# A change to a kernel

A Trainium2 kernel in Tile for eight cores. Each change is traced through the code before it is run; then its result is given, and at the end why.

## The inputs

From the reference program:

~~~python
kernel_name = 'mk_sandwich_d1_jaxref_r4_185ccd'
_drawn_inputs = setup_float32
def setup_float32(seed: int=0):
    np.random.seed(seed)
    _w = jnp.asarray
    def _L0_attn_setup():
        import jax, jax.numpy as jnp
        import numpy as np
        EMBED = 1024
        HEADS = 16
        HEAD_DIM = EMBED // HEADS
        ROT = 64
        B, S = (1, 512)
        MASK_VAL = -1000000000.0
        def _rotate_every_two(x):
            r = jnp.stack((x[..., 1::2], x[..., ::2]), axis=-1)
            return r.reshape(x.shape)
        def _fixed_pos_embedding(seq_len, rot_dim):
            inv_freq = 1.0 / 10000.0 ** (jnp.arange(0, rot_dim, 2, dtype=jnp.float32) / rot_dim)
            t = jnp.arange(seq_len, dtype=jnp.float32)
            sinusoid = jnp.einsum('i,j->ij', t, inv_freq)
            return (jnp.sin(sinusoid), jnp.cos(sinusoid))
        def _apply_rotary(x, sin, cos):
            sin = jnp.repeat(sin[None, :, None, :], 2, axis=3)
            cos = jnp.repeat(cos[None, :, None, :], 2, axis=3)
            return x * cos + _rotate_every_two(x) * sin
        key = jax.random.key(0)
        ks = jax.random.split(key, 5)
        sc = 0.02
        return {'hidden_states': jax.random.normal(ks[0], (B, S, EMBED), jnp.float32), 'Wq': jax.random.normal(ks[1], (EMBED, EMBED), jnp.float32) * sc, 'Wk': jax.random.normal(ks[2], (EMBED, EMBED), jnp.float32) * sc, 'Wv': jax.random.normal(ks[3], (EMBED, EMBED), jnp.float32) * sc, 'Wo': jax.random.normal(ks[4], (EMBED, EMBED), jnp.float32) * sc}
    _L0_attn_in = _L0_attn_setup()
    def _L0_ffn_setup():
        import jax, jax.numpy as jnp
        import numpy as np
        ALPHA = 32
        R = 16
        SCALING = ALPHA / R
        key = jax.random.key(0)
        k1, k2, k3, k4 = jax.random.split(key, 4)
        B_, S, D = (4, 512, 1024)
        H, r, O = (8, R, 1024)
        x = jax.random.normal(k1, (B_, S, D), dtype=jnp.float32)
        A = jax.random.normal(k2, (H, r, D), dtype=jnp.float32) * 0.02
        Bm = jax.random.normal(k3, (H, O, r), dtype=jnp.float32) * 0.02
        Wr = jax.random.normal(k4, (H, D), dtype=jnp.float32) * 0.02
        br = jnp.zeros((H,), dtype=jnp.float32)
        return {'x': x, 'A': A, 'B': Bm, 'Wr': Wr, 'br': br}
    _L0_ffn_in = _L0_ffn_setup()
    _d = {'L0_attn_hidden_states': _L0_attn_in['hidden_states'], 'L0_attn_Wq': _L0_attn_in['Wq'], 'L0_attn_Wk': _L0_attn_in['Wk'], 'L0_attn_Wv': _L0_attn_in['Wv'], 'L0_attn_Wo': _L0_attn_in['Wo'], 'L0_ffn_A': _L0_ffn_in['A'], 'L0_ffn_B': _L0_ffn_in['B'], 'L0_ffn_Wr': _L0_ffn_in['Wr'], 'L0_ffn_br': _L0_ffn_in['br']}
    _x0 = _d['L0_attn_hidden_states']
    _d['L0_attn_hidden_states'] = jax.random.normal(jax.random.fold_in(jax.random.key(0), 1), (4, 512, 1024), dtype=_x0.dtype)
    del _x0
    return _d
def setup_float32(seed=0):
    import zlib
    import numpy as np
    out = dict(_drawn_inputs(seed))
    spreads = {'L0_ffn_br': (0.0, 0.1)}
    factors = {}
    for name, (base, spread) in spreads.items():
        noise = np.random.default_rng([zlib.crc32(name.encode()), seed]).standard_normal(out[name].shape)
        drawn = base * np.exp(spread * noise) if base else spread * noise
        out[name] = jnp.asarray(drawn.astype(out[name].dtype))
    for name, factor in factors.items():
        out[name] = (out[name] * factor).astype(out[name].dtype)
    return out
def setup_inputs():
    return {k: jnp.asarray(v).astype(jnp.bfloat16) for k, v in setup_float32(0).items()}
~~~

## The kernel

This version passes the check below.

~~~python
import numpy as np
import ml_dtypes
from concourse import bass, mybir
from concourse.libnrt import (
    PhysicalAddress,
    get_dma_mask_from_physical,
    logical_to_physical_core_id,
)
ACT = mybir.ActivationFunctionType
OP = mybir.AluOpType
AX = mybir.AxisListType
ET = mybir.EngineType
BF = mybir.dt.bfloat16
F32 = mybir.dt.float32
EPS = 1e-5
NEG = -1.0e30
def input_shard_spec():
    return {
        "L0_attn_hidden_states": (("core_a", "core_b"), None, None),
        "L0_attn_Wq": (None, "hbm"),
        "L0_attn_Wk": (None, "hbm"),
        "L0_attn_Wv": (None, "hbm"),
    }
def _rope_table():
    inv = (1.0 / 10000.0 ** (np.arange(0, 64, 2, dtype=np.float32) / 64)).astype(np.float32)
    ang = np.arange(512, dtype=np.float32)[:, None] * inv[None, :]
    s, c = np.sin(ang), np.cos(ang)
    tab = np.zeros((128, 512), np.float32)
    for p in range(128):
        i = (p % 64) // 2
        tab[p] = (c[:, i] + s[:, i]) if p % 2 == 0 else (c[:, i] - s[:, i])
    return 0.25 * tab
def _consts():
    eye = np.eye(128, dtype=np.float32)
    basis = np.zeros((128, 128), np.float32)
    for i in range(0, 128, 2):
        basis[i, i] = basis[i, i + 1] = basis[i + 1, i] = 1.0
        basis[i + 1, i + 1] = -1.0
    r = np.arange(64)
    half = np.where(r[None, :] <= r[:, None], 0.0, NEG)
    lhs0, lhs1 = np.zeros((64, 128)), np.zeros((64, 128))
    lhs0[r, r] = 1.0
    lhs1[r[:63], 64 + r[:63]] = 1.0
    lhs1[63, 0:64] = 1.0
    rhs1 = half.copy()
    rhs1[63] = NEG
    low = np.tile(np.concatenate([lhs0, lhs1, half, rhs1], axis=1), (2, 1))
    return np.concatenate([eye, basis, low], axis=1).astype(ml_dtypes.bfloat16)
def _perm():
    eye = np.eye(128, dtype=np.float32)
    return np.concatenate([eye, np.roll(eye, 64, axis=1)], axis=0).astype(ml_dtypes.bfloat16)
def _pair():
    q = np.arange(128)
    return np.where(q[:, None] % 64 == q[None, :] % 64, 0.5, 0.0).astype(np.float32)
def _route(arm, rank):
    ph = logical_to_physical_core_id(arm.logical - arm.logical % 8 + rank, arm.node_id_4)
    return dict(
        pid=PhysicalAddress.from_phys(ph).pnc,
        routing_id=arm.pa.rid,
        dma_engine_mask=get_dma_mask_from_physical(arm.pa.phys, ph),
    )
def _engines(arm, src, dst):
    base = arm.logical - arm.logical % 8
    ps = logical_to_physical_core_id(base + src, arm.node_id_4)
    pd = logical_to_physical_core_id(base + dst, arm.node_id_4)
    return bin(get_dma_mask_from_physical(ps, pd)).count("1")
def kernel(tc, ins, outs):
    nc = tc.nc
    out = outs[0].ap().flatten_outer_dims()
    consts_d = nc.inline_tensor(_consts())
    rope_d = nc.inline_tensor(_rope_table())
    perm_d = nc.inline_tensor(_perm())
    pair_d = nc.inline_tensor(_pair())
    drams = dict(consts=consts_d, rope=rope_d, perm=perm_d, pair=pair_d)
    with (
        tc.sbuf_pool(name="w", bufs=1) as w,
        tc.sbuf_pool(name="wk", bufs=2) as wk,
        tc.sbuf_pool(name="sm", bufs=4) as sm,
        tc.psum_pool(name="ps", bufs=1) as ps,
    ):
        arecv = [w.tile([128, 4, 64], BF, name=f"arecv{t}") for t in range(4)]
        recv = [w.tile([128, 8, 512], BF, name=f"recv{t}") for t in range(4)]
        with tc.collective(
            replica_groups=[list(range(8))],
            shared_outs=[t[:] for t in arecv + recv],
            sems=8,
        ) as cc:
            _Kernel(tc, nc, ins, out, drams, w, wk, sm, ps, arecv, recv, cc).order()
class _Kernel:
    def __init__(self, tc, nc, ins, out, drams, w, wk, sm, ps, arecv, recv, cc):
        self.tc, self.nc, self.ins, self.out, self.d = tc, nc, ins, out, drams
        self.w, self.wk, self.sm, self.ps = w, wk, sm, ps
        self.arecv, self.recv, self.cc = arecv, recv, cc
    def load(self):
        nc, w, ins = self.nc, self.w, self.ins
        x = ins["L0_attn_hidden_states"]
        pid = nc.sync.partition_id()
        h = pid % 2
        self.xt = xt = w.tile([128, 4, 1024], BF, name="xt")
        self.cst = cst = w.tile([128, 5, 128], BF, name="cst")
        self.wv = w.tile([128, 8, 512], BF, name="wv")
        self.wkk = w.tile([128, 8, 512], BF, name="wkk")
        self.wq = w.tile([128, 8, 512], BF, name="wq")
        self.wo = w.tile([128, 8, 1024], BF, name="wo")
        self.rope = w.tile([128, 512], F32, name="rope")
        self.perm = w.tile([128, 128], BF, name="perm")
        self.pair = w.tile([128, 128], F32, name="pair")
        self.xo = w.tile([128, 4, 512], BF, name="xo")
        self.bn = w.tile([128, 8, 128], BF, name="bn")
        self.an = w.tile([128, 1024], BF, name="an")
        self.wrn = w.tile([8, 1024], BF, name="wrn")
        self.brb = w.tile([128, 8], BF, name="brb")
        nc.scalar.preload_act_table_set("natural_log_exp_and_others")
        for t in range(2):
            nc.sync.dma_start(out=xt[:, t, :], in_=x[0, t * 128:(t + 1) * 128, :])
        nc.scalar.dma_start(out=cst[:], in_=self.d["consts"][:, :].rearrange("p (a c) -> p a c", a=5))
        v = ins["L0_attn_Wv"][:, :].rearrange("(k p) c -> p k c", p=128)
        for g in range(2):
            nc.sync.dma_start(out=self.wv[:, g * 4:(g + 1) * 4, :], in_=v[:, g * 4:(g + 1) * 4, :])
        for g in range(2):
            for tile, name in ((self.wkk, "L0_attn_Wk"), (self.wq, "L0_attn_Wq")):
                v = ins[name][:, :].rearrange("(k p) c -> p k c", p=128)
                nc.sync.dma_start(out=tile[:, :, g * 256:(g + 1) * 256], in_=v[:, :, g * 256:(g + 1) * 256])
            if g == 0:
                nc.sync.dma_start(out=self.rope[:], in_=self.d["rope"][:, :])
                for t in range(2, 4):
                    nc.sync.dma_start(out=xt[:, t, :], in_=x[0, t * 128:(t + 1) * 128, :])
        nc.sync.dma_start(out=self.an[:], in_=ins["L0_ffn_A"][:, :, :].rearrange("h r d -> (h r) d"))
        nc.sync.dma_start(out=self.wrn[:], in_=ins["L0_ffn_Wr"][:, :])
        nc.sync.dma_start(out=self.bn[:], in_=ins["L0_ffn_B"][:, :, :].rearrange("h (p i) r -> p h (i r)", p=128))
        nc.sync.dma_start(out=self.brb[:], in_=ins["L0_ffn_br"][:].unsqueeze(0).to_broadcast([128, 8]))
        nc.sync.dma_start(out=self.perm[:], in_=self.d["perm"][bass.ds(h * 128, 128), :])
        wod = ins["L0_attn_Wo"]
        for g in range(2):
            row = h * 512 if g == 0 else 512 - h * 512
            nc.sync.dma_start(
                out=self.wo[:, g * 4:(g + 1) * 4, :],
                in_=wod[bass.ds(row, 512), :].rearrange("(k p) c -> p k c", p=128),
            )
        nc.sync.dma_start(out=self.pair[:], in_=self.d["pair"][:, :])
        for t in range(4):
            for g in range(2):
                nc.sync.dma_start(out=self.xo[g * 64:(g + 1) * 64, t, :],
                                  in_=x[0, bass.ds(h * 64 + t * 128, 64), g * 512:(g + 1) * 512])
        self.ident, self.basis = cst[:, 0, :], cst[:, 1, :]
        self.eps = w.tile([128, 1], F32, name="eps")
        nc.gpsimd.memset(self.eps[:], EPS)
        self.leps = w.tile([128, 1], F32, name="leps")
        nc.gpsimd.memset(self.leps[:], float(np.log(EPS / 256.0)))
        self.vt = w.tile([128, 4, 512], BF, name="vt")
        self.xnT = w.tile([128, 8, 512], BF, name="xnT")
        self.kqT = w.tile([128, 4, 2, 512], BF, name="kqT")
    def bank(self, tag, shape, dt=F32, bufs=1):
        return self.ps.tile(shape, dt, name=tag, bufs=bufs)
    def wide(self, shape):
        self.turn += 1
        return self.bank("kq" if self.turn > 8 else ("kq", "y", "pp")[self.turn % 3], shape)
    def tr(self, shape):
        return self.ps.tile(shape, BF, name="tr")
    def rsqrt(self, v, scale, bias):
        nc = self.nc
        lg = self.sm.tile([128, 1], F32, name="lg")
        nc.scalar.activation(lg[:], v, ACT.Ln, bias=bias, scale=scale)
        rs = self.sm.tile([128, 1], F32, name="rs")
        nc.scalar.activation(rs[:], lg[:], ACT.Exp, scale=-0.5)
        return rs[:], lg[:]
    def ln_stats(self, t):
        nc, sm, xt = self.nc, self.sm, self.xt
        st = sm.tile([128, 2, 6], F32, name="st")
        for g in range(2):
            nc.vector.bn_stats(st[:, g, :], xt[:, t, g * 512:(g + 1) * 512])
        mv = sm.tile([128, 2], F32, name="mv")
        nc.vector.bn_aggr(mv[:], st[:])
        r, _ = self.rsqrt(mv[:, 1:2], 1.0, self.eps[:])
        xn = self.xn[t] = self.wk.tile([128, 1024], BF, name="xn", bufs=4)
        nc.vector.tensor_scalar(xn[:], xt[:, t, :], mv[:, 0:1], r, op0=OP.subtract, op1=OP.mult)
    def ln_flip(self, t):
        nc, xn = self.nc, self.xn[t]
        tr = self.tr([128, 8, 128])
        for c in range(8):
            nc.tensor.transpose(tr[:, c, :], xn[:, c * 128:(c + 1) * 128], self.ident)
        nc.vector.tensor_copy(self.xnT[:, :, t * 128:(t + 1) * 128], tr[:])
    def vproj(self, t):
        nc = self.nc
        p = self.wide([128, 512])
        for c in range(8):
            nc.tensor.matmul(p[:], self.xnT[:, c, t * 128:(t + 1) * 128], self.wv[:, c, :], start=c == 0, stop=c == 7)
        nc.scalar.copy(self.vt[:, t, :], p[:])
    def kq_mm(self, j, u):
        nc = self.nc
        p = self.wide([128, 2, 256])
        for i, wt in enumerate((self.wkk, self.wq)):
            for c in range(8):
                nc.tensor.matmul(p[:, i, :], wt[:, c, j * 128:(j + 1) * 128], self.xnT[:, c, u * 256:(u + 1) * 256],
                                 start=c == 0, stop=c == 7)
        raw = self.wk.tile([128, 2, 256], BF, name="kqraw")
        nc.scalar.copy(raw[:], p[:])
        self.kqp[j, u] = p, raw
    def kq_rot(self, j, u):
        nc = self.nc
        p, raw = self.kqp.pop((j, u))
        nc.tensor.matmul(p[:].rearrange("p a b -> p (a b)"), self.basis, raw[:].rearrange("p a b -> p (a b)"),
                         start=True, stop=True)
        nc.vector.tensor_tensor(self.kqT[:, j, :, u * 256:(u + 1) * 256], p[:],
                                self.rope[:, u * 256:(u + 1) * 256].unsqueeze(1).to_broadcast([128, 2, 256]),
                                op=OP.mult)
    def scores(self, t, j):
        nc, kqT = self.nc, self.kqT
        if j == 0:
            self.ssum[t] = self.w.tile([128, 8], F32, name=f"ssum{t}")
        nk = 128 * (t + 1)
        s = [self.bank("s", [128, 512], bufs=3) for _ in range(2)]
        for e in range(2):
            r = slice(64 * e, 64 * e + 64)
            nc.tensor.matmul(s[e][:, 0:nk], kqT[r, j, 1, t * 128:(t + 1) * 128], kqT[r, j, 0, 0:nk],
                             start=True, stop=False, skip_group_check=True)
        for half in range(2):
            for e in range(2):
                r = slice(64 * e, 64 * e + 64)
                c0 = nk - 128 + 64 * half
                nc.tensor.matmul(s[e][:, c0:c0 + 64], self.cst[r, 2 + half, :],
                                 self.cst[r, 4, half * 64:(half + 1) * 64], start=False, stop=True,
                                 skip_group_check=True)
        p = self.wk.tile([128, 2, 512], BF, name="p", bufs=3)
        for e in range(2):
            nm = self.sm.tile([128, 1], F32, name="nm")
            nc.vector.tensor_reduce(nm[:], s[e][:, 0:nk], axis=AX.X, op=OP.max, negate=True)
            nc.scalar.activation(p[:, e, 0:nk], s[e][:, 0:nk], ACT.Exp, bias=nm[:],
                                 accum_out=self.ssum[t][:, 2 * j + e:2 * j + e + 1])
        self.probs[t, j] = p
    def flip(self, t, j):
        nc = self.nc
        p = self.probs.pop((t, j))
        tr = self.tr([128, 2, 4, 128])
        for e in range(2):
            for k in range(t + 1):
                nc.tensor.transpose(tr[:, e, k, :], p[:, e, k * 128:(k + 1) * 128], self.ident)
        pT = self.wk.tile([128, 2, 4, 128], BF, name="pT", bufs=3)
        if t > 1 and j % 2:
            nc.scalar.copy(pT[:, :, 0:t + 1, :], tr[:, :, 0:t + 1, :])
        else:
            nc.vector.tensor_copy(pT[:, :, 0:t + 1, :], tr[:, :, 0:t + 1, :])
        self.flips[t, j] = pT
    def values(self, t, j):
        nc = self.nc
        if j == 0:
            self.otok[t] = self.w.tile([128, 8, 64], BF, name=f"otok{t}")
        av = self.bank("av", [128, 2, 64])
        pT = self.flips.pop((t, j))
        for e in range(2):
            hd = 2 * j + e
            for k in range(t + 1):
                nc.tensor.matmul(av[:, e, :], pT[:, e, k, :], self.vt[:, k, hd * 64:(hd + 1) * 64],
                                 start=k == 0, stop=k == t, skip_group_check=True)
        rec = self.sm.tile([128, 2, 1], F32, name="rec")
        nc.vector.reciprocal(rec[:, :, 0], self.ssum[t][:, 2 * j:2 * j + 2])
        nc.vector.tensor_tensor(self.otok[t][:, 2 * j:2 * j + 2, :], av[:], rec[:].to_broadcast([128, 2, 64]),
                                op=OP.mult)
    def attn_close(self, t):
        nc, w = self.nc, self.w
        otok = self.otok[t]
        ot = otok[:].rearrange("p h d -> p (h d)")
        p = self.ps.tile([128, 4, 128], F32, name="tr")
        for c in range(4):
            nc.tensor.matmul(p[:, c, :], ot[:, c * 128:(c + 1) * 128], self.perm[:], start=True, stop=True,
                             skip_group_check=True)
        asend = w.tile([128, 4, 64], BF, name=f"asend{t}")
        aown = w.tile([128, 4, 64], BF, name=f"aown{t}")
        nc.vector.tensor_copy(asend[:], p[:, :, 64:128])
        nc.scalar.copy(aown[:], p[:, :, 0:64])
        return asend, aown
    def wo_center(self):
        nc, w = self.nc, self.w
        sums = w.tile([128, 8], F32, name="wosum")
        nm = w.tile([128, 8], F32, name="womean")
        for c in range(8):
            junk = self.wk.tile([128, 1024], BF, name="junk")
            nc.scalar.activation(junk[:], self.wo[:, c, :], ACT.Copy, accum_out=sums[:, c:c + 1])
            nc.vector.tensor_scalar(nm[:, c:c + 1], sums[:, c:c + 1], 1.0 / 1024.0, None, op0=OP.mult)
            nc.vector.tensor_scalar(self.wo[:, c, :], self.wo[:, c, :], nm[:, c:c + 1], None, op0=OP.subtract)
            yield
    def prepare(self):
        nc, w = self.nc, self.w
        self.aw = aw = w.tile([128, 8, 136], BF, name="aw")
        self.bm = bm = w.tile([128, 1024], BF, name="bm")
        mus = []
        for n, src in ((128, self.an), (8, self.wrn)):
            sm_ = w.tile([n, 1], F32, name=f"asum{n}")
            junk = self.wk.tile([128, 1024], BF, name="junk")
            nc.scalar.activation(junk[0:n, :], src[:], ACT.Copy, accum_out=sm_[:])
            mu = w.tile([n, 1], F32, name=f"amu{n}")
            nc.vector.tensor_scalar(mu[:], sm_[:], 1.0 / 1024.0, None, op0=OP.mult)
            nc.vector.tensor_scalar(src[:], src[:], mu[:], None, op0=OP.subtract)
        bp = w.tile([128, 8, 8, 16], BF, name="bp")
        nc.gpsimd.tensor_copy(bp[:], self.bn[:].rearrange("p h (i r) -> p i h r", i=8))
        yield
        for n, src, col in ((128, self.an, 0), (8, self.wrn, 128)):
            tr = self.tr([128, 8, n])
            for c in range(8):
                nc.tensor.transpose(tr[:, c, :], src[:, c * 128:(c + 1) * 128], self.ident[0:n, 0:n])
            nc.vector.tensor_copy(aw[:, :, col:col + n], tr[:])
            yield
        mv = w.tile([128, 4, 2], F32, name="xomv")
        for t in range(4):
            st = self.sm.tile([128, 1, 6], F32, name="sto")
            nc.vector.bn_stats(st[:, 0, :], self.xo[:, t, :])
            nc.vector.bn_aggr(mv[:, t, :], st[:])
        yield
        p = self.bank("pp", [128, 8])
        nc.tensor.matmul(p[:], self.pair[:], mv[:].rearrange("p a b -> p (a b)"), start=True, stop=True)
        self.nmx = w.tile([128, 8], F32, name="nmx")
        nc.vector.tensor_scalar(self.nmx[:], p[:], -1.0, None, op0=OP.mult)
        tr = self.tr([128, 8, 128])
        for i in range(8):
            nc.tensor.transpose(tr[:, i, :], bp[:, i, :, :].rearrange("p h r -> p (h r)"), self.ident)
        bsum = w.tile([128, 1], F32, name="bsum")
        braw = w.tile([128, 8, 128], BF, name="braw")
        nc.scalar.activation(braw[:], tr[:], ACT.Copy, accum_out=bsum[:])
        bmu = w.tile([128, 1], F32, name="bmu")
        nc.vector.tensor_scalar(bmu[:], bsum[:], 1.0 / 1024.0, None, op0=OP.mult)
        nc.vector.tensor_scalar(bm[:].rearrange("q (p i) -> q i p", i=8), braw[:], bmu[:], None, op0=OP.subtract)
        yield
        yield
        tr = self.tr([128, 8, 128])
        for c in range(8):
            nc.tensor.transpose(tr[:, c, :], bm[:, c * 128:(c + 1) * 128], self.ident)
        bT = w.tile([128, 8, 128], BF, name="bT")
        nc.vector.tensor_copy(bT[:], tr[:])
        yield
        g = self.bank("pp", [128, 128])
        for c in range(8):
            nc.tensor.matmul(g[:], bT[:, c, :], bT[:, c, :], start=c == 0, stop=c == 7)
        self.gram = w.tile([128, 2, 128], BF, name="gram")
        nc.vector.tensor_copy(self.gram[:, 0, :], g[:])
        nc.vector.tensor_tensor(self.gram[:, 1, :], g[:], self.gram[:, 0, :], op=OP.subtract)
    def sumsq(self, src, bias, p):
        nc = self.nc
        sq = self.sm.tile([128, 1], F32, name="sq")
        junk = self.wk.tile([128, 512], BF, name="junk2")
        nc.scalar.activation(junk[:], src, ACT.Square, bias=bias, accum_out=sq[:])
        nc.tensor.matmul(p, self.pair[:], sq[:], start=True, stop=True, skip_group_check=True)
        return p
    def post(self, t, aown):
        nc, sm, wk = self.nc, self.sm, self.wk
        yt, pt = (("y", "pp"), ("y", "pp"), ("kq", "s"), ("s", "s"))[t]
        nb = 3 if yt == "s" else 1
        y = self.bank(yt, [128, 512], bufs=nb)[:]
        pp = self.bank(pt, [128, 512], bufs=3 if pt == "s" else 1)[:]
        for c in range(8):
            src = aown if c < 4 else self.arecv[t]
            for g in range(2):
                nc.tensor.matmul(y[g * 64:(g + 1) * 64, :], src[:, c % 4, :], self.wo[:, c, g * 512:(g + 1) * 512],
                                 start=c == 0, stop=c == 7, skip_group_check=True)
        yield
        v1 = self.sumsq(y, 0.0, pp[:, 0:1])
        r1, _ = self.rsqrt(v1, 1.0 / 512.0, self.eps[:])
        yield
        x1 = wk.tile([128, 512], BF, name="x1")
        nc.vector.scalar_tensor_tensor(x1[:], y, r1, self.xo[:, t, :], op0=OP.mult, op1=OP.add)
        tr = self.bank(yt, [128, 4, 128], BF, nb)
        for c in range(4):
            nc.tensor.transpose(tr[:, c, :], x1[:, c * 128:(c + 1) * 128], self.ident)
        x1T = wk.tile([128, 4, 128], BF, name="x1T")
        nc.vector.tensor_copy(x1T[:], tr[:])
        yield
        r2, l2 = self.rsqrt(self.sumsq(x1[:], self.nmx[:, 2 * t:2 * t + 1], pp[:, 1:2]), 1.0 / 512.0, self.eps[:])
        w2 = sm.tile([128, 1], F32, name="w2")
        nc.scalar.activation(w2[:], l2, ACT.Exp, bias=self.leps[:])
        lw = pp[:, 8:144]
        for c in range(8):
            for dup in range(2):
                nc.tensor.matmul(lw[dup * 64:(dup + 1) * 64, :], x1T[:, c % 4, (c // 4) * 64:(c // 4 + 1) * 64],
                                 self.aw[:, c, :], start=c == 0, stop=c == 7, skip_group_check=True)
        z = sm.tile([128, 8], F32, name="z")
        nc.vector.scalar_tensor_tensor(z[:], lw[:, 128:136], r2, self.brb[:], op0=OP.mult, op1=OP.add)
        nz = sm.tile([128, 1], F32, name="nz")
        nc.vector.tensor_reduce(nz[:], z[:], axis=AX.X, op=OP.max, negate=True)
        ez = sm.tile([128, 8, 1], F32, name="ez")
        sz = sm.tile([128, 1], F32, name="sz")
        nc.scalar.activation(ez[:, :, 0], z[:], ACT.Exp, bias=nz[:], accum_out=sz[:])
        lo = wk.tile([128, 8, 16], BF, name="lo")
        nc.vector.tensor_tensor(lo[:], lw[:, 0:128].rearrange("p (h r) -> p h r", h=8),
                                ez[:].to_broadcast([128, 8, 16]), op=OP.mult)
        lof = lo[:].rearrange("p h r -> p (h r)")
        e3 = sm.tile([128, 1], F32, name="e3")
        nc.gpsimd.tensor_scalar(e3[:], sz[:], sz[:], w2[:], op0=OP.mult, op1=OP.mult)
        yield
        trl = self.bank(yt, [128, 128], BF, nb)
        nc.tensor.transpose(trl[:], lof, self.ident)
        loT = wk.tile([128, 128], BF, name="loT")
        nc.vector.tensor_copy(loT[:], trl[:])
        yield
        u = pp[:, 144:272]
        for i in range(2):
            nc.tensor.matmul(u, loT[:], self.gram[:, i, :], start=i == 0, stop=i == 1, skip_group_check=True)
        f = self.bank(yt, [128, 512], bufs=nb)[:]
        for g in range(2):
            nc.tensor.matmul(f[g * 64:(g + 1) * 64, :], loT[:, g * 64:(g + 1) * 64], self.bm[:, g * 512:(g + 1) * 512],
                             start=True, stop=True, skip_group_check=True)
        junk = wk.tile([128, 128], F32, name="junk3")
        q = sm.tile([128, 1], F32, name="q")
        nc.vector.tensor_tensor_reduce(junk[:], u, lof, 1.0, 0.0, OP.mult, OP.add, q[:])
        r3, _ = self.rsqrt(q[:], 1.0 / 1024.0, e3[:])
        nc.vector.scalar_tensor_tensor(self.recv[t][:, 0, :], f, r3, x1[:], op0=OP.mult, op1=OP.add)
    def exchange(self, xt=None, asend=None, gts=()):
        nc, cc = self.nc, self.cc
        outv = self.out.rearrange("(b t h k) c -> t k b h c", b=4, t=4, h=2)
        for arm in self.tc.SwitchCoreId([ET.Pool, ET.SP, ET.Activation] if gts else [ET.Pool]):
            r = arm.logical % 8
            if asend is not None:
                cc.remote_dma(self.arecv[xt][:], asend[:], remote_sem=cc.sems[xt], **_route(arm, r ^ 1))
                cc.wait_inc(cc.sems[xt], _engines(arm, r ^ 1, r), acquire=[self.arecv[xt][:]])
            for gt in gts:
                rv = self.recv[gt]
                if r:
                    cc.remote_dma(rv[:, r, :], rv[:, 0, :], remote_sem=cc.sems[4 + gt], **_route(arm, 0))
                    continue
                cc.wait_inc(cc.sems[4 + gt], sum(_engines(arm, q, 0) for q in range(1, 8)), acquire=[rv[:, 1:8, :]])
                for n in range(4):
                    g, hh = n // 2, n % 2
                    eng = nc.scalar if g and gt == 3 else nc.sync
                    eng.dma_start(out=outv[gt, :, :, hh, g * 512:(g + 1) * 512],
                                  in_=rv[g * 64:(g + 1) * 64, hh::2, :])
    def warm(self, n):
        if not n:
            return
        d = self.bank("tr", [128, 512])
        for _ in range(n):
            self.nc.tensor.matmul(d[:], self.dummy[:, 0:128], self.dummy[:], start=True, stop=True,
                                  skip_group_check=True)
    def order(self):
        self.kqp, self.probs, self.flips, self.ssum, self.otok, self.alive, self.posts = {}, {}, {}, {}, {}, [], []
        self.turn, self.xn = 0, {}
        self.dummy = self.w.tile([128, 512], BF, name="dummy")
        self.nc.vector.memset(self.dummy[:], 0.0)
        self.load()
        with self.tc.manual_schedule(engines={ET.PE, ET.Activation}):
            self.first()
        self.rest()
    def first(self):
        self.warm(11)
        for t in range(2):
            self.ln_stats(t)
        for t in range(2):
            self.ln_flip(t)
        for t in range(2):
            self.vproj(t)
        self.kq_mm(0, 0)
        for t in range(2, 4):
            self.ln_stats(t)
        self.kq_mm(1, 0)
        self.kq_rot(0, 0)
        self.kq_mm(2, 0)
        self.kq_rot(1, 0)
        for n in range(7):
            self.step(n)
    def advance(self):
        for g in list(self.posts):
            if next(g, self) is self:
                self.posts.remove(g)
    def rest(self):
        for n in range(7, 19):
            self.step(n)
        with self.tc.manual_schedule(engines={ET.PE}):
            while len(self.posts) > 1:
                self.advance()
                self.warm(1)
            self.exchange(gts=[2])
            while self.posts:
                self.advance()
                self.warm(2)
        self.exchange(gts=[3])
    def fill(self, n):
        if n in (1, 2):
            self.ln_flip(n + 1)
            if n == 1:
                self.kq_rot(3, 0)
            self.vproj(n + 1)
        kq = {0: (3, 0), 4: (0, 1), 6: (1, 1), 8: (2, 1), 10: (3, 1)}.get(n)
        if kq:
            self.kq_mm(*kq)
        rot = {0: (2, 0), 5: (0, 1), 7: (1, 1), 9: (2, 1), 11: (3, 1)}.get(n)
        if rot:
            self.kq_rot(*rot)
        if n == 1:
            self.centering = self.wo_center()
            self.posts.append(self.prepare())
        if n >= 1:
            next(self.centering, None)
        for _ in range(1 if n < 8 or n > 14 else 2):
            self.advance()
    def step(self, n):
        its = [(0, 0), (0, 1), (0, 2), (0, 3), (1, 0), (1, 1), (1, 2), (1, 3), (2, 0), (2, 1), (3, 0), (2, 2), (2, 3),
               (3, 1), (3, 2), (3, 3)]
        if n < 16:
            self.scores(*its[n])
        if 2 <= n < 18:
            self.flip(*its[n - 2])
        self.fill(n)
        if n >= 3:
            t, j = its[n - 3]
            self.values(t, j)
            if j == 3:
                asend, aown = self.attn_close(t)
                self.exchange(t, asend, [t - 2] if t >= 2 else [])
                self.alive.append((t, aown))
        if self.alive and (not self.posts or self.alive[0][0] >= 2):
            self.posts.append(self.post(*self.alive.pop(0)))
~~~

## The check

Each version is built for the chip and then run in the instruction-level simulator with its race detector on. The run must end, and the outputs must be finite and agree with the reference within bounds. A version can fail by a data race, a semaphore race, a deadlock, NaN or inf, wrong values, a read of memory that it has not written, or a refusal by the build. The simulator fills memory that was never written with NaN and refuses most reads of bytes that still belong to an earlier tile. Tile gives a tile its slot at its first write; tiles of one tag take their slots in the order in which the code first writes them, while other ready work may be reordered; a deadlock over slots is found when the kernel is built. The race detector takes semaphore waits and drains, with what follows from them, as order. Queue order serves between TensorE's matmuls and transposes, except in the row-tile case below; on another engine it does not order a compute instruction's write after an earlier compute instruction's read, whatever the distance. It also counts as data races, when nothing orders them, two engines on one PSUM bank and 32-partition quadrant, reads included; two matmuls from different row tiles of one tiling mode into one bank and quadrant; and two Pool instructions in which different Q7 cores both read or both write the same 16 partitions, the cores being counted from each operand's start partition. A wait on an engine's compute instruction covers its earlier compute instructions. Most reads of SBUF or PSUM bytes last written under another tensor's name are refused, padding included.

## Change 1, to the kernel above

~~~diff
--- before.py
+++ after.py
@@ -154,7 +154,7 @@
         return self.ps.tile(shape, dt, name=tag, bufs=bufs)
     def wide(self, shape):
         self.turn += 1
-        return self.bank("kq" if self.turn > 8 else ("kq", "y", "pp")[self.turn % 3], shape)
+        return self.bank("kq" if self.turn > 10 else ("kq", "y", "pp")[self.turn % 3], shape)
     def tr(self, shape):
         return self.ps.tile(shape, BF, name="tr")
     def rsqrt(self, v, scale, bias):
@@ -176,7 +176,7 @@
         nc.vector.tensor_scalar(xn[:], xt[:, t, :], mv[:, 0:1], r, op0=OP.subtract, op1=OP.mult)
     def ln_flip(self, t):
         nc, xn = self.nc, self.xn[t]
-        tr = self.tr([128, 8, 128])
+        tr = self.bank("av" if t % 2 else "tr", [128, 8, 128], BF)
         for c in range(8):
             nc.tensor.transpose(tr[:, c, :], xn[:, c * 128:(c + 1) * 128], self.ident)
         nc.vector.tensor_copy(self.xnT[:, :, t * 128:(t + 1) * 128], tr[:])
@@ -271,14 +271,18 @@
         return asend, aown
     def wo_center(self):
         nc, w = self.nc, self.w
-        sums = w.tile([128, 8], F32, name="wosum")
         nm = w.tile([128, 8], F32, name="womean")
-        for c in range(8):
-            junk = self.wk.tile([128, 1024], BF, name="junk")
-            nc.scalar.activation(junk[:], self.wo[:, c, :], ACT.Copy, accum_out=sums[:, c:c + 1])
-            nc.vector.tensor_scalar(nm[:, c:c + 1], sums[:, c:c + 1], 1.0 / 1024.0, None, op0=OP.mult)
-            nc.vector.tensor_scalar(self.wo[:, c, :], self.wo[:, c, :], nm[:, c:c + 1], None, op0=OP.subtract)
+        for g in range(2):
+            c4 = slice(4 * g, 4 * g + 4)
+            part = w.tile([128, 4, 512], F32, name="wopart")
+            nc.gpsimd.tensor_tensor(part[:], self.wo[:, c4, 0:512], self.wo[:, c4, 512:1024], op=OP.add)
+            for n in (256, 128, 64):
+                nc.gpsimd.tensor_tensor(part[:, :, 0:n], part[:, :, 0:n], part[:, :, n:2 * n], op=OP.add)
             yield
+            nc.vector.tensor_reduce(nm[:, c4], part[:, :, 0:64], axis=AX.X, op=OP.add)
+            nc.vector.tensor_scalar(nm[:, c4], nm[:, c4], 1.0 / 1024.0, None, op0=OP.mult)
+            for c in range(4 * g, 4 * g + 4):
+                nc.vector.tensor_scalar(self.wo[:, c, :], self.wo[:, c, :], nm[:, c:c + 1], None, op0=OP.subtract)
     def prepare(self):
         nc, w = self.nc, self.w
         self.aw = aw = w.tile([128, 8, 136], BF, name="aw")
@@ -342,11 +346,13 @@
         return p
     def post(self, t, aown):
         nc, sm, wk = self.nc, self.sm, self.wk
-        yt, pt = (("y", "pp"), ("y", "pp"), ("kq", "s"), ("s", "s"))[t]
+        yt, pt = (("s", "s"), ("y", "pp"), ("y", "pp"), ("kq", "s"))[t]
         nb = 3 if yt == "s" else 1
         y = self.bank(yt, [128, 512], bufs=nb)[:]
         pp = self.bank(pt, [128, 512], bufs=3 if pt == "s" else 1)[:]
         for c in range(8):
+            if c == 4:
+                yield
             src = aown if c < 4 else self.arecv[t]
             for g in range(2):
                 nc.tensor.matmul(y[g * 64:(g + 1) * 64, :], src[:, c % 4, :], self.wo[:, c, g * 512:(g + 1) * 512],
@@ -421,10 +427,10 @@
                     eng = nc.scalar if g and gt == 3 else nc.sync
                     eng.dma_start(out=outv[gt, :, :, hh, g * 512:(g + 1) * 512],
                                   in_=rv[g * 64:(g + 1) * 64, hh::2, :])
-    def warm(self, n):
+    def warm(self, n, tag="tr"):
         if not n:
             return
-        d = self.bank("tr", [128, 512])
+        d = self.bank(tag, [128, 512], bufs=3 if tag == "s" else 1)
         for _ in range(n):
             self.nc.tensor.matmul(d[:], self.dummy[:, 0:128], self.dummy[:], start=True, stop=True,
                                   skip_group_check=True)
@@ -438,11 +444,12 @@
             self.first()
         self.rest()
     def first(self):
-        self.warm(11)
+        self.warm(11, "s")
         for t in range(2):
             self.ln_stats(t)
-        for t in range(2):
-            self.ln_flip(t)
+        self.ln_flip(0)
+        self.warm(3, "s")
+        self.ln_flip(1)
         for t in range(2):
             self.vproj(t)
         self.kq_mm(0, 0)
@@ -465,33 +472,38 @@
             while len(self.posts) > 1:
                 self.advance()
                 self.warm(1)
-            self.exchange(gts=[2])
+            self.exchange(gts=[3])
             while self.posts:
                 self.advance()
                 self.warm(2)
-        self.exchange(gts=[3])
+        self.exchange(gts=[0])
     def fill(self, n):
-        if n in (1, 2):
-            self.ln_flip(n + 1)
-            if n == 1:
-                self.kq_rot(3, 0)
-            self.vproj(n + 1)
-        kq = {0: (3, 0), 4: (0, 1), 6: (1, 1), 8: (2, 1), 10: (3, 1)}.get(n)
-        if kq:
-            self.kq_mm(*kq)
-        rot = {0: (2, 0), 5: (0, 1), 7: (1, 1), 9: (2, 1), 11: (3, 1)}.get(n)
-        if rot:
-            self.kq_rot(*rot)
+        if n == 0:
+            self.kq_mm(3, 0)
+            self.kq_rot(2, 0)
+            self.ln_flip(2)
         if n == 1:
+            self.ln_flip(3)
+            self.kq_rot(3, 0)
+            self.kq_mm(0, 1)
             self.centering = self.wo_center()
+        if n == 2:
+            self.vproj(2)
+            self.kq_rot(0, 1)
+        if n == 4:
+            self.vproj(3)
             self.posts.append(self.prepare())
-        if n >= 1:
+        if n in (3, 5, 7):
+            self.kq_mm((n - 1) // 2, 1)
+        if n in (4, 6, 8):
+            self.kq_rot((n - 2) // 2, 1)
+        if n in (1, 4, 7):
             next(self.centering, None)
-        for _ in range(1 if n < 8 or n > 14 else 2):
+        for _ in range(1 if n < 4 or n > 14 else 2):
             self.advance()
     def step(self, n):
-        its = [(0, 0), (0, 1), (0, 2), (0, 3), (1, 0), (1, 1), (1, 2), (1, 3), (2, 0), (2, 1), (3, 0), (2, 2), (2, 3),
-               (3, 1), (3, 2), (3, 3)]
+        its = [(1, 0), (1, 1), (1, 2), (1, 3), (2, 0), (2, 1), (2, 2), (3, 0), (2, 3), (3, 1), (3, 2), (0, 0), (3, 3),
+               (0, 1), (0, 2), (0, 3)]
         if n < 16:
             self.scores(*its[n])
         if 2 <= n < 18:
@@ -502,7 +514,7 @@
             self.values(t, j)
             if j == 3:
                 asend, aown = self.attn_close(t)
-                self.exchange(t, asend, [t - 2] if t >= 2 else [])
+                self.exchange(t, asend, {3: [1], 0: [2]}.get(t, []))
                 self.alive.append((t, aown))
-        if self.alive and (not self.posts or self.alive[0][0] >= 2):
+        if self.alive and (not self.posts or self.alive[0][0] in (0, 3)):
             self.posts.append(self.post(*self.alive.pop(0)))
~~~

### Trace

1. Hunks in order.
 - `wide`: the "kq"-only tag starts after turn 10, not 8.
 - `ln_flip`: odd t uses PSUM tag "av", even t "tr", bf16 [128, 8, 128].
 - `wo_center`: row sums move to Pool halving adds in `wopart`, with a DVE reduce and two yields in place of eight.
 - `post`: tags rotate, so t=0 gets ("s","s") and t=3 gets ("kq","s"); a yield is added at c == 4.
 - `warm`: a tag argument; `first` warms on "s" with three extra matmuls between flips.
 - `rest`: the last exchanges become gts [3], then [0].
 - `fill`: new positions for `ln_flip`, `vproj`, `kq_mm`, `kq_rot`, `wo_center` and `prepare`.
 - `step`: `its` starts at (1, 0) and puts t=0 late; the exchange and post conditions follow.

2. `wide` turns. vproj(0), vproj(1) take turns 1, 2 (y, pp). kq_mm(0,0), (1,0), (2,0) take 3, 4, 5 (kq, y, pp). fill(0) gives kq_mm(3,0) turn 6 (kq); kq_rot(0,0) in `first` has already read the old kq tile. kq_mm(0,1) is turn 7 (y), after kq_rot(1,0). vproj(2) is 8 (pp), after kq_rot(2,0) in fill(0). kq_mm(1,1) at n=3 is 9 (kq), after kq_rot(3,0) at n=1. vproj(3) is 10 (y), after kq_rot(0,1) at n=2. kq_mm(2,1) at n=5 is 11 (kq), after kq_rot(1,1) at n=4; kq_mm(3,1) at n=7 is 12 (kq), after kq_rot(2,1) at n=6. Every holder is drained by an earlier line, so no slot cycle arises here.

3. `ln_flip` on "av": 8 × 128 × 2 bytes = 2 KiB, one bank. Tags remain kq, y, pp, tr, av at one bank each and s at three: eight banks. ln_flip(3) runs in fill(1), while values, the other user of "av", begins at n=3. `self.bank` passes bufs=1 there as in `values`. It closes on `if n >= 3:`.

4. `wo_center`. The first `next` at n=1 reads `wo[:, 0:4, :]` on Pool; both operands are SBUF, so Pool may take them. Part shrinks 512 → 256 → 128 → 64 columns; `part[:, :, 0:n]` and `part[:, :, n:2 * n]` are disjoint, and the output equals the first input element for element. All operands start at partition 0, so each Q7 core stays on its own 16 partitions. The sum of 64 columns over 1024 inputs is scaled by 1/1024, which is the row mean. At n=4 group 0 is finished, and group 1's `wopart` first write follows the DVE reduce of group 0. At n=7 group 1 is finished, before `self.advance()` in the same fill.

5. Does a post read `wo` before centering ends? values at n=6 takes its[3] = (1,3), so post(1) is appended at the end of step 6 and first advanced in fill(7), after `next(self.centering, None)`. That closes.

6. `prepare` is appended at n=4 and needs eight advances: two each at n=4, 5, 6, 7. post(1) starts at n=7 and reads `nmx` and `gram` later. Both use "pp": prepare's `g` is written on the second advance of n=7, while post(1)'s pp is first written on its third call, at n=8. Slots follow first writes, so g goes first.

7. Exposure of k and q columns. The reads are in `scores`: `kqT[r, j, 1, t * 128:(t + 1) * 128]` and `kqT[r, j, 0, 0:nk]`. The only writer is `kq_rot`: `self.kqT[:, j, :, u * 256:(u + 1) * 256]`. For t = 2, q columns are 256:384 and nk = 384, so the u = 1 half of pair j must be rotated first. `step` calls `self.scores(*its[n])` before `self.fill(n)`, so a rotation in fill(n) helps only step n+1 onward.

8. By hand.
 - n=0..3: (1,0) to (1,3) need u=0 only. kq_rot(0,0) and (1,0) are in `first`, (2,0) in fill(0), (3,0) in fill(1). All are in time.
 - n=4: (2,0) needs kq_rot(0,1), in fill(2). In time.
 - n=5: (2,1) needs kq_rot(1,1); fill(4) gives (4−2)//2 = 1. In time.
 - n=6: (2,2) needs kq_rot(2,1); fill(6) gives (6−2)//2 = 2. It comes after scores(2,2) in the same step.
 - n=7: (3,0) needs kq_rot(0,1). In time.
 - n=8: (2,3) needs kq_rot(3,1), in fill(8). Late again.
 - n=9 and later: (3,1), (3,2), (3,3) all follow.

9. Could anything else write `kqT[:, 2, :, 256:512]` before step 6? The tile comes from `w` with one write site, in `kq_rot`; the calls up to then are (0,0), (1,0), (2,0), (3,0), (0,1), (1,1). None covers j=2, u=1. Could the scheduler turn the order round? Tile derives dependencies from the traced order: the read comes first in the code, so the later `tensor_tensor` waits for it as a write after a read. `first` also fixes PE order through step 6, with the scores matmul ahead of kq_rot(2,1)'s matmul. The tile already has its slot from its first write, so the build has no reason to stop on an absent slot.

10. Effect: the scores(2,2) matmul takes as stationary operand bytes of `kqT[r, 2, 1, 256:384]` that no instruction has written, and as moving operand columns 256:384 of k, also unwritten. The simulator holds NaN there. The row maximum, Exp and the attention output would then carry NaN, but the cause and first event is the unwritten read.

11. Remaining places. Post order: post(1) takes seven calls, n=7 to 10, before the gts [1] exchange at n=15. post(2), appended at n=11, takes n=12 to 15, before the gts [2] exchange at n=18. post(3) is appended at n=15, post(0) at n=18. The s tag then carries post(3)'s pp and post(0)'s y and pp, three slots, and post(0)'s next "s" tile follows the last read of y. The loop `while len(self.posts) > 1` ends with post(3), then gts [3], then post(0) and gts [0]: each row tile is sent once. No earlier fault is seen.

12. Weighing: one certain fault, on every schedule, at step 6: scores(2,2) reads pair 2's second half before kq_rot(2,1); (2,3) at step 8 repeats it. No build-time cycle was found ahead of it. The forecast is a read of never-written memory, with NaN as its consequence.

Verdict before the run: it reads memory that it has not written, or goes out of bounds (chance of passing: 3 in 100).

### Result

The version read memory that it had not written, or went out of bounds.

~~~text
concourse.bass_interp.WorkerFailure: Worker process crashed during simulation: 1 (exit code 1), 2 (exit code 1), 3 (exit code 1), 4 (exit code 1), 5 (exit code 1), 6 (exit code 1), 7 (exit code 1), 8 (exit code 1)
Worker 1 raised RuntimeError: Attempt to read data for sbuf tensor kqT_174 (id: 33) accessed memory that's uninitialized
(The other workers' errors are in this exception's `raised`, and on stderr.)
~~~

## Trying a fix

Step 8 of the trace found this fault: `kqT_174`, the tensor in worker 1's message, is `kqT`. Reordered `its` puts (2, 2) at step 6 and (2, 3) at step 8, each before its pair's `kq_rot` in the same step's `fill`.

~~~diff
--- before.py
+++ after.py
@@ -503,5 +503,5 @@
             self.advance()
     def step(self, n):
-        its = [(1, 0), (1, 1), (1, 2), (1, 3), (2, 0), (2, 1), (2, 2), (3, 0), (2, 3), (3, 1), (3, 2), (0, 0), (3, 3),
+        its = [(1, 0), (1, 1), (1, 2), (1, 3), (2, 0), (2, 1), (3, 0), (2, 2), (3, 1), (2, 3), (3, 2), (0, 0), (3, 3),
                (0, 1), (0, 2), (0, 3)]
         if n < 16:
~~~

(3, 0) and (3, 1) at steps 6 and 8 need only pairs 0 and 1; (2, 2) and (2, 3) at steps 7 and 9 follow the rotations in fill(6) and fill(8). attn_close(2) moves to step 12, so post(2) takes 2, 2, 1, 1 and 1 calls at steps 13 to 17 and still ends before gts [2] at step 18. Bank tags keep their order. The main risk is a fault in the Pool sums, the "s" slots or the exchanges that this one hid. Chance of passing: 80 in 100.

The patched version passed the check.

The run confirms the read order; nothing in the patched version was run on a chip. The patch cures the fault: `(2, 2)` and `(2, 3)` now read what their pair's earlier rotation wrote, and Tile makes each read wait for that write. It gives up the change's places for `(2, 2)` and `(2, 3)`, each one step later, and with the latter `attn_close(2)` and post(2). Another place to mend is `fill`, with pair 2's projection and rotation called by n = 5 and pair 3's by n = 7.

## Why change 1 failed

The rule comes from the code: `scores` runs before `fill(n)`, so a rotation in `fill(n)` serves only scores from n + 1 on, and Tile keeps the traced read before the later write. Before the change, `(2, 2)` stood at n = 11 and `(2, 3)` at n = 12, after rotations at n = 9 and n = 11. A chip would be harmed too: the scores would be computed from leftover SBUF bytes (not run).

The trace in hindsight. Step 8 decided it, with step 9 excluding another writer.

Step 5 is false in "appended at the end of step 6 and first advanced in fill(7)": `prepare` has had six of its eight advances then, so `posts` is not empty; post(1) is appended at the end of step 7 and first advanced in `fill(8)`. Its conclusion about `wo` stands. Step 6 is false in "post(1) starts at n=7" and "third call, at n=8": the true steps are n = 8 and n = 9. Step 11 is false in "n=7 to 10": the true range is n = 8 to 11.

The result settles the absent build-time cycle. The repeat at `(2, 3)`, which the trace named, is absent from the patched version.

To carry over. When a change reorders a work list whose items read halves produced by a separate schedule, tabulate for each item the step of its read and of its producer, and count whether the producer is called before or after the read within the same step.
